# A change to a kernel

A Trainium2 kernel in raw Bass. Each change is traced through the code before it is run; then its result is given, and at the end why.

## The inputs

From the reference program:

~~~python
kernel_name = 'mk_sandwich_d1_jaxref_r8_143cb6'
~~~

The reference program's inputs, by name, type and shape:

~~~text
L0_attn_u: float32 [4, 1024, 256]
L0_attn_in_proj_kernel: float32 [256, 1288]
L0_attn_conv1d_weight: float32 [768, 4]
L0_attn_conv1d_bias: float32 [768]
L0_attn_dt_bias: float32 [8]
L0_attn_A_log: float32 [8]
L0_attn_D: float32 [8]
L0_attn_norm_weight: float32 [512]
L0_attn_out_proj_kernel: float32 [512, 256]
L0_ffn_gate_W_packed: int32 [2048, 128]
L0_ffn_gate_scales: float32 [2048, 8]
L0_ffn_up_W_packed: int32 [2048, 128]
L0_ffn_up_scales: float32 [2048, 8]
L0_ffn_down_W_packed: int32 [256, 1024]
L0_ffn_down_scales: float32 [256, 64]
~~~

## The kernel

This version passes the check below. Parts that the changes do not touch are left out, as marked.

~~~python
from contextlib import ExitStack
import numpy as np
import concourse.bass as bass
from concourse import mybir
ALU = mybir.AluOpType
ACT = mybir.ActivationFunctionType
F32 = mybir.dt.float32
F32R = mybir.dt.float32r
F16 = mybir.dt.float16
BF16 = mybir.dt.bfloat16
I32 = mybir.dt.int32
U8 = mybir.dt.uint8
P = 128
BATCH, SEQ, DM = 4, 1024, 256
HEADS, HD, DI, NSTATE, TAPS = 8, 64, 512, 128, 4
CONV = DI + 2 * NSTATE
ZX = 2 * DI + 2 * NSTATE + HEADS
XBC = DI + HEADS
MLP, SBLK = 2048, 32
EPS = 1e-5
BLK = 512
NBLK = BATCH * SEQ // BLK + 1
SUB = 256
CH = 128
KD = DM // P
KI = DI // P
CT = CONV // P
NT = MLP // P
TT = BLK // P
TINY = 1e-30
LOW_SIGN_HIGH_SIZE = (1 << 12) + (1 << 21)
HIGH_SIGN_LOW_SIZE = (1 << 24) + (1 << 9)
TOP = -(1 << 31)
CODE_SCALE = 2.0 ** 14
PIECE = 512
PIECES = MLP // PIECE
MATS = 3
PASSES = ((0, 0), (0, 1), (1, 0))
MAMBA_BANKS = dict(xt=("xt",), cs=("cs",), ip=("ip",), z=("z",), gb=("gb",),
                   xtr=("xtr",), yo=("yo",), yd=("yd",), st=("st",), yt=("yt",), out=("out",))
FFN_BANKS = dict(x1t=("x1t",), gu=("gate", "up"))
ORDER = {
# ... lines 43 to 53 left out
        silu:5 split:10< gelu:11< exps:1 split:11< decay_matrix:4 decay_matrix:5 decay_matrix:6 decay_matrix:7
        gb_copy:1 gelu:12< xn_split:0> split:12< gelu:13< yt_split:2 square:2 split:13< gelu:14< square:3
        yt_split:3 gelu:15< split:14< split:15< gate:0> x1_split:0 gate:1> dt_bias:0> taps:0> taps:1> x1_split:1
        taps:2>""",
    "dve": """
        decays:0 inter:0< inter:1< conv:1 inter:2< sums:0 conv:2 decay_sums:0 decay_sums:1 decay_sums:2 inter:3<
        xdt:0 stats1:1 gb_copy:0 decay_sums:3 decayed_products:0 xn:1 inter:4< yoff:0 ydiag:0 decayed_products:1
        state:0 inter:5< yt_split:0 inter:6< xdt:1 stats2:0 yoff:1 ln2:0 ydiag:1 xn_split:1 state:1 inter:7<
        yt_split:1 x1n:0 conv:3 inter:8< stats2:1 dt_bias:1 ln2:1 softplus:1 conv:4 inter:9< decays:1 inter:10<
        stats1:0> conv:5 sums:1 decay_sums:4 decay_sums:5 decay_sums:6 gb_copy:1 xn:0> inter:11< decay_sums:7
        decayed_products:2 decayed_products:3 xdt:2 inter:12< yoff:2 inter:13< xn_split:0> ydiag:2 state:2
        yt_split:2 xdt:3 stats2:2 yoff:3 ln2:2 ydiag:3 state:3 inter:14< x1n:1 yt_split:3 inter:15< x1n:2
        stats2:3 dt_bias:0> ln2:3 fin:0< x1n:3 x1_split:0 conv:0> x1_split:1 softplus:0> ln4:0<""",
    "pool": """
        split:0< split:1< split:2< xdt:0 split:3< stats1:1 yoff:0 split:4< split:5< split:6< stats2:0 xdt:1
        yoff:1 ln2:0 split:7< split:8< stats2:1 split:9< stats1:0> split:10< split:11< xdt:2 ln2:1 yoff:2
        split:12< split:13< xdt:3 stats2:2 yoff:3 ln2:2 split:14< split:15< stats2:3 ln2:3 fin:0<""",
}
FIRST = {
    "pe": """
        xt:1 ip:3 z:3 z:4 ip:4 ip:5 cs:1 z:5 ct:1 gb:1 yo:2 xtr:2 st:2 xt:0> yd:2 yt:2
        xtr:3 out:2 yo:3 yd:3 st:3 yt:3 out:3 z:0> z:1> ip:0> ip:1> x1t:1 ip:2> z:2> cs:0> gu:0 ct:0>         gu:1 gb:0> xtr:0> gu:2 dn:0 gu:3 yo:0> yd:0> st:0> dn:1 dn:2 yt:0> xtr:1> gu:4 gu:5
# ... lines 76 to 79 left out
    "act": """
# ... lines 81 to 85 left out
        silu:0> silu:1> silu:2> exps:0> split:0 decay_sums:0> decay_matrix:0> decay_sums:1> decay_matrix:1>
        gelu:1 split:1 gelu:2 gb_copy:0> split:2 decay_sums:2> decay_matrix:2> decay_sums:3> decay_matrix:3>
        gelu:3 square:0> split:3 yt_split:0> gelu:4 split:4 gelu:5 split:5 xn_split:1> gelu:6 yt_split:1>
        square:1> split:6 gelu:7 split:7 gelu:8 split:8 taps:3> gelu:9 gate:3> gate:4> dt_bias:1> taps:4>
        gelu:10 silu:3> split:9 taps:5> split:10 silu:4> gate:5> silu:5> decay_sums:4> decay_matrix:4>
        decay_sums:5> exps:1> decay_matrix:5> decay_sums:6> decay_matrix:6> decay_sums:7> decay_matrix:7>
        gelu:11 gelu:12 split:11 gb_copy:1> split:12 xn_split:0>> gelu:13 square:2> yt_split:2> split:13 gelu:14
        gelu:15 split:14 yt_split:3> x1_split:0> split:15 square:3> gate:0>> gate:1>> taps:0>> dt_bias:0>>
        x1_split:1> taps:1>> taps:2>>""",
    "dve": """
        stats1:1 xn:1 wi_split:0 wo_split:0 rates:0 dq:0 wo_lo:0 dq:1 scale:0 stats1:0> scale:1 xn:0> dq:2
        xn_split:1 scale:2 dl:1 dq:3 dq:4 scale:3 scale:4 dt_bias:1 dq:5 conv:3 dl:4 scale:5 softplus:1 conv:4
        decays:1 conv:5 sums:1 dq:6 dl:5 dq:7 dq:8 dq:9 dl:3 gb_copy:1 scale:6 decayed_products:2 xdt:2 yoff:2
        dl:2 decayed_products:3 ydiag:2 state:2 xn_split:0> scale:7 dq:10 xdt:3 yt_split:2 dl:0 dq:11 scale:8
        scale:9 yoff:3 stats2:2 ydiag:3 ln2:2 dl:7 yt_split:3 scale:10 state:3 stats2:3 scale:11 dt_bias:0>
        ln2:3 dl:6 x1n:2 x1n:3 conv:0> softplus:0> x1_split:1 conv:1> decays:0> conv:2> sums:0> dl:10 inter:0
        dl:8 dl:11 dl:9 gb_copy:0> inter:1 decayed_products:0> inter:2 xdt:0> yoff:0> ydiag:0> state:0> inter:3
        stats1:1> xdt:1> yt_split:0> xn:1> inter:4 decayed_products:1> inter:5 yoff:1> stats2:0> ydiag:1> ln2:0>
        yt_split:1> inter:6 state:1> xn_split:1> inter:7 inter:8 stats2:1> dt_bias:1> ln2:1> inter:9 conv:3>
        softplus:1> conv:4> inter:10 decays:1> conv:5> sums:1> stats1:0>> gb_copy:1> decayed_products:2> xn:0>>
        decayed_products:3> inter:11 xdt:2> inter:12 yoff:2> xn_split:0>> ydiag:2> state:2> inter:13 x1n:0>
        x1n:1> yt_split:2> inter:14 xdt:3> yoff:3> stats2:2> ydiag:3> ln2:2> yt_split:3> state:3> inter:15
        x1n:2> stats2:3> dt_bias:0>> ln2:3> x1_split:0> x1n:3> conv:0>> fin:0 x1_split:1> softplus:0>> ln4:0""",
    "pool": """
        stats1:1 wi_split:0 stats1:0> xdt:2 yoff:2 xdt:3 yoff:3 stats2:2 ln2:2 stats2:3 ln2:3 split:0 split:1
        xdt:0> split:2 yoff:0> split:3 stats1:1> xdt:1> split:4 yoff:1> split:5 stats2:0> split:6 split:7
        split:8 ln2:0> stats2:1> stats1:0>> split:9 split:10 xdt:2> yoff:2> split:11 split:12 ln2:1> split:13
        xdt:3> yoff:3> stats2:2> ln2:2> split:14 stats2:3> ln2:3> split:15 fin:0""",
}
LAST = {
    "pe": """
        gu:0< gu:1< gu:2< dn:0< gu:3< dn:1< gu:4< dn:2< gu:5< dn:3< gu:6< dn:4< gu:7< dn:5< gu:8< dn:6< gu:9< dn:7< gu:10< dn:8< gu:11< dn:9< gu:12< dn:10< gu:13< dn:11< gu:14< dn:12< gu:15< dn:13< dn:14< dn:15<""",
    "act": """
# ... lines 119 to 124 left out
SUMS_ON_ACT = ((0, 1), (1, 0), (1, 1))
# ... lines 126 to 133 left out
            steps[engine].append((name, int(k), whose[token[len(step):]]))
    return steps
ORDER, FIRST, LAST = parse(ORDER), parse(FIRST), parse(LAST)
PER_HALF = dict(stats1=1, xn=1, xt=1, xn_split=1, dt_bias=1, softplus=1, cs=1,
                decays=1, ct=1, sums=1, exps=1,
                decay_sums=4, decay_matrix=4, ip=3, taps=3, conv=3, silu=3, z=3, gate=3, gb=1, gb_copy=1,
                decayed_products=2, xtr=2, xdt=2, yo=2, yoff=2, yd=2, st=2, state=2, ydiag=2, square=2, yt=2,
                yt_split=2, out=2, stats2=2, ln2=2, x1n=2, x1t=1, x1_split=1)
AWAY = dict(before=-1, this=0, next=1, after=2)
def there(name, k, i):
    if not isinstance(i, int):
        return True
    if name in PER_HALF and (i, k // PER_HALF[name]) in ((0, 0), (NBLK - 1, 1)):
        return False
    return 0 <= i < NBLK
def tiles(f):
    if isinstance(f, int) and f in (0, NBLK - 1):
        return range(TT // 2, TT) if f == 0 else range(TT // 2)
    return range(TT)
def halves(f):
    return slice(tiles(f)[0] // 2, tiles(f)[-1] // 2 + 1)
def columns(f):
    return slice(CH * tiles(f)[0], CH * (tiles(f)[-1] + 1))
def iteration_steps(engine):
    return ORDER[engine]
def bank_uses(banks):
    return [(use, k, whose, name) for name, k, whose in iteration_steps("pe") for use in banks.get(name, ())]
def build(nc, u, in_proj, conv_w, conv_b, dt_bias_in, a_log, d_skip, norm_w, out_proj,
          packed, scales, out):
    ctx = ExitStack()
    with ctx:
        def sb(name, shape, dt=F32, stack=ctx):
            return stack.enter_context(nc.sbuf_tensor(name, shape, dt))
        def sem(name):
            return ctx.enter_context(nc.semaphore(name))
# ... lines 169 to 180 left out
        upto = sb("upto", [P, P])
# ... lines 182 to 193 left out
        xn = sb("xn", [P, 2, DM])
        xnt = sb("xnt", [P, 2, KD, SUB], F32R)
        raw = sb("raw", [P, 2, 2, SUB + TAPS - 1])
        hist = sb("hist", [P, CT, TAPS - 1])
        xc = sb("xc", [P, CT, SUB])
        sz = sb("sz", [P, 2, DI])
        xdt = sb("xdt", [P, DI])
        t1 = sb("t1", [P, DI])
        yg = sb("yg", [P, DI])
        state = sb("state", [P, DI])
        yt = sb("yt", [P, 2, KI, CH], F32R)
        da = sb("da", [P, CH])
        csr = sb("csr", [P, CH])
        ct_ = sb("ct_", [P, 3, 2 * HEADS])
        ex = sb("ex", [P, 2, 3, 2, HEADS])
# ... lines 209 to 238 left out
        lmat = sb("lmat", [P, 2, HEADS, CH])
        gb = sb("gb", [P, 4, CH])
        xdd = sb("xdd", [P, DI])
# ... lines 242 to 245 left out
        mb = [ctx.enter_context(nc.psum_tensor(f"mb{b}", [P, 512], F32)) for b in range(3)]
        fb = [ctx.enter_context(nc.psum_tensor(f"fb{b}", [P, 512], F32)) for b in range(3)]
        db = [ctx.enter_context(nc.psum_tensor(f"db{b}", [P, 512], F32)) for b in range(2)]
# ... lines 249 to 251 left out
        rows_spread = [sem(f"rows_spread{c}") for c in range(2)]
# ... lines 253 to 264 left out
        wi_z_ready = sem("wi_z_ready")
# ... lines 266 to 270 left out
        codes_ready = sem("codes_ready")
        piece_f32 = sem("piece_f32")
        piece_hi = sem("piece_hi")
        piece_lo = [sem(f"piece_lo{q}") for q in range(MATS * PIECES)]
        per_block = dict(
            var1=2, rstd1=2, xn=2, xt=2, xnt_hi=2, xnt=2, dt_read=2, spn=2, spe=2, softln=2, da=2,
            cs=2, ex=2, cs_read=2, ct=2, ct_read=2, sums=2, upto_s=8, lmat=8, ip=6, raw=6, tap=6, hin=6, conv=6, xc=6, hist=6,
            z=6, sz=6, gb=2, gm=2, gbs=2, m=4, xtr=4, xdt=4, skip=4, xdd=4, yo=4, t1=4, yd=4, st=4,
            decayed=4, yskip=4, ydiag=4, state=4, y=4, yt=4, ssq=4, yt_hi=4, yts=4, out=4,
            var2=4, rstd2=4, attn=4, x1=4, var3=4, rstd3=4, x1n=4,
            x1t=2, x1t_hi=2, x1ts=2, gate=NT, up=NT, gelu=NT, inter=NT, hi=NT, lo=NT, down=NT,
            var4=1, rstd4=1, d_read=1, outs=2,
            ln1_link=4, dt_link=12, conv_link=30, out_link=24, fin_link=3)
        s = {name: sem("s_" + name) for name in per_block}
        whole = ("gate", "up", "gelu", "inter", "hi", "lo", "down", "var4", "rstd4", "d_read", "fin_link")
        def count(name, i, k):
            absent = 0 if name in whole else per_block[name] // 2
            return i * per_block[name] - absent + (k + 1)
        def wait_before(eng, name, i, k):
            value = count(name, i, k)
            if not isinstance(value, int) or value > 0:
                eng.wait_ge(s[name], value)
# ... lines 293 to 296 left out
        m_bank = {use[:2]: mb[n % 3] for n, use in enumerate(m_uses)}
        f_bank = {use[:2]: fb[n % 3] for n, use in enumerate(f_uses)}
        def drive(eng, engine, do, prologue):
            def run(steps, i, par):
                for name, k, whose in steps:
                    away = AWAY[whose]
                    if there(name, k, i + away):
                        do[name](i + away, par if away % 2 == 0 else 1 - par, k)
            prologue()
            run(FIRST[engine], 0, 0)
            for i in range(2, NBLK):
                run(iteration_steps(engine), i, i % 2)
            run(LAST[engine], NBLK, 1)
        rows = nc.dram_tensor("rows", (2, 2 * HEADS, CH), F32, kind="Internal").ap()
        def halves_before(i, j):
            return 2 * i + j - 1
        u_v = u.rearrange("b (h c p) d -> (b h) p c d", c=2, p=P)
        o_v = out.rearrange("b (h c p) d -> (b h) p c d", c=2, p=P)
        def per_head(ap):
            return ap.rearrange("p (h q) -> p h q", h=HEADS)
        def spread_heads(ap):
            return ap.unsqueeze(2).broadcast_to([P, HEADS, HD])
        def weight_piece(mat, part, c0):
            if mat < 2:
                return (wg, wu)[mat][:, part, :, c0:c0 + PIECE].rearrange("p e (g n) -> p e g n", n=DM)
            n0 = 2 * (c0 // DM)
            return wd[:, part, n0:n0 + 2 * PIECE // DM, :].rearrange("p (g e) n -> p e g n", e=2)
        def flat(q, part, half):
            mat, c0 = q % MATS, q // MATS * PIECE
            if mat < 2:
                return (wg_raw, wu_raw)[mat][:, part, half, c0:c0 + PIECE]
            n0 = c0 // P + half * PIECE // DM
            return wd_raw[:, part, n0:n0 + PIECE // DM, :].rearrange("p g n -> p (g n)")
        def words(q):
            return flat(q, 0, 0).bitcast(I32)
        def scale_of(q):
            return flat(q, 0, 1)
        def spread_of(q):
            return flat(q, 1, 0).bitcast(I32)
        def piece(q, part):
            return weight_piece(q % MATS, part, q // MATS * PIECE)
        def product(q):
            mat, c0 = q % MATS, q // MATS * PIECE
            if mat < 2:
                return (wg_raw, wu_raw)[mat][:, 1, :, c0:c0 + PIECE].rearrange("p e (g n) -> p e g n", n=DM)
            n0 = 2 * (c0 // DM)
            return wd_raw[:, 1, n0:n0 + 2 * PIECE // DM, :].rearrange("p (g e) n -> p e g n", e=2)
        def by_half(ap, f):
            return ap[:, columns(f)].rearrange("p (h t) -> p h t", t=SUB)
        block = ctx.enter_context(nc.Block())
        @block.sync
        def _(sp):
            def load_x(i, j):
                src = u_v[bass.ds(i * 2 + (j - 1), 1)].rearrange("o p c d -> (o p) c d")
                sp.dma_start(xin[:, j, :, :], src).then_inc(x_loaded[j], 16)
            def next_x(i, j):
                if there("ln2", 2 * j + 1, i + 1) and (i, j) != (0, 0):
                    sp.wait_ge(s["attn"], count("attn", i, 2 * j + 1))
                    load_x(i + 1, j)
            def spread_rows(i, j):
                if not there("cs", j, i):
                    return
                n = halves_before(i, j)
                sp.wait_ge(s["cs_read"], count("cs_read", i, j))
                sp.dma_start(rows[n % 2], csr[0:2 * HEADS, :]).then_inc(rows_stored, 16)
                sp.wait_ge(rows_stored, 16 * n + 16)
                for c in range(2):
                    if n == 0:
                        sp.wait_ge(wi_ready, 2)
                        sp.wait_ge(wi_z_ready, 1)
                    else:
                        sp.wait_ge(s["yd"], count("yd", i, 2 * j + c - 2))
                    sp.dma_start(lmat[:, c, :, :].rearrange("p h l -> p (h l)"),
                                 rows[n % 2, HEADS * c:HEADS * c + HEADS, :].rearrange("h l -> (h l)").partition_broadcast(P)
                                 ).then_inc(rows_spread[c], 16)
            load_x(0, 1)
            wi_rows = in_proj.rearrange("(k p) n -> p k n", p=P)
            sp.dma_start(wi_raw[:, :, DI:], wi_rows[:, :, DI:]).then_inc(wi_loaded[0], 16)
            sp.dma_start(wi_raw[:, :, 0:DI], wi_rows[:, :, 0:DI]).then_inc(wi_loaded[1], 16)
            for q in range(MATS * PIECES):
                mat, c0 = q % MATS, q // MATS * PIECE
                if q == 0:
                    sp.dma_start(wo_raw[:], out_proj.rearrange("(k p) n -> p k n", p=P)).then_inc(wo_loaded, 16)
                if q == 2:
                    load_x(1, 0)
                sp.dma_start(words(q), packed[mat, :, c0:c0 + PIECE]).then_inc(words_loaded[q], 16)
                sp.dma_start(scale_of(q), scales[mat, :, c0:c0 + PIECE].unsqueeze(1)
                             .broadcast_to([8, SBLK // 2, PIECE])).then_inc(scales_loaded[q], 16)
            def store(f, par):
                for j in range(tiles(f)[0] // 2, tiles(f)[-1] // 2 + 1):
                    sp.wait_ge(s["outs"], count("outs", f, j))
                    dst = o_v[bass.ds(f * 2 + (j - 1), 1)].rearrange("o p c d -> (o p) c d")
                    sp.dma_start(dst, xb[:, par, 2 * j:2 * j + 2, :]).then_inc(out_stored, 16)
            for i in range(NBLK + 1):
                for j in range(2):
                    spread_rows(i, j)
                    next_x(i, j)
                if i > 0:
                    store(i - 1, (i - 1) % 2)
            sp.wait_ge(out_stored, 32 * (NBLK - 1))
        @block.gpsimd
        def _(pool):
            def consts():
                n = [0]
                def link(ins):
                    n[0] += 1
                    ins.then_inc(setup, 1)
                    pool.wait_ge(setup, n[0])
                link(pool.memset(ident[:], 0.0))
                pool.affine_select(out=ident[:], in_=ident[:], compare_op=ALU.not_equal, fill=1.0, base=0,
                                   pattern=[[-1, P]], channel_multiplier=1).then_inc(ident_ready, 1)
                pool.memset(neg_half[:], -0.5)
                pool.memset(state[:], 0.0)
                pool.memset(hist[:], 0.0)
                pool.memset(da[:], 0.0)
                link(pool.memset(upto[:], 1.0))
                pool.affine_select(out=upto[:], in_=upto[:], compare_op=ALU.is_ge, fill=0.0, base=0,
                                   pattern=[[1, P]], channel_multiplier=-1).then_inc(consts_ready, 1)
            def wi_split(i, par, _):
                pool.wait_ge(wi_hi, 3)
                pool.tensor_tensor(wi[:, 1, :, 0:DI], wi_raw[:, :, 0:DI], wi[:, 0, :, 0:DI].bitcast(F32),
                                   ALU.subtract).then_inc(wi_z_ready, 1)
            def rstd(name, dst, src, i, k):
                pool.wait_ge(s["var" + name], count("var" + name, i, k))
                pool.tensor_tensor(dst, src, neg_half[:, 0:src.shape[1]], ALU.pow).then_inc(s["rstd" + name], 1)
            def stats1(i, par, j):
                rstd("1", rs1[:], ve1[:], i, j)
            def xdt_(i, par, q):
                pool.wait_ge(s["ex"], count("ex", i, q // 2))
                pool.wait_ge(s["xdt"], count("xdt", i, q))
                pool.tensor_tensor(per_head(xdd[:]), per_head(xdt[:]), spread_heads(ex[:, q // 2, 1, q % 2, :]),
                                   ALU.mult).then_inc(s["xdd"], 1)
            def yoff(i, par, q):
                pool.wait_ge(s["yo"], count("yo", i, q))
                pool.tensor_tensor(per_head(state[:]), per_head(state[:]), spread_heads(ex[:, q // 2, 2, q % 2, :]),
                                   ALU.mult).then_inc(s["decayed"], 1)
                pool.wait_ge(s["t1"], count("t1", i, q))
                pool.tensor_tensor(yg[:], yg[:], t1[:], ALU.add).then_inc(s["yskip"], 1)
            def stats2(i, par, q):
                rstd("2", rs2[:], ve2[:], i, q)
            def ln2(i, par, q):
                rstd("3", rs3[:, q:q + 1], ve3[:], i, q)
            def split(f, par, n):
                pool.wait_ge(s["hi"], count("hi", f, n))
                hs = halves(f)
                pool.tensor_tensor(hl[:, hs, n % 2, 1, :], hid[:, hs, n % 2, :], hl[:, hs, n % 2, 0, :].bitcast(F32),
                                   ALU.subtract).then_inc(s["lo"], 1)
            def fin(f, par, _):
                at = slice(tiles(f)[0], tiles(f)[-1] + 1)
                rstd("4", rs4[:, at], ve4[:, at], f, 0)
            drive(pool, "pool", dict(wi_split=wi_split, stats1=stats1, stats2=stats2, xdt=xdt_, yoff=yoff, ln2=ln2, split=split, fin=fin), consts)
        @block.scalar
        def _(act):
            def wi_split(i, par, _):
                act.wait_ge(wi_loaded[0], 16)
                act.activation(wi[:, 0, :, XBC:], wi_raw[:, :, DI:DI + CONV], ACT.Copy).then_inc(wi_hi, 1)
                act.activation(wi[:, 0, :, DI:XBC], wi_raw[:, :, DI + CONV:], ACT.Copy).then_inc(wi_hi, 1)
            def wi_z(i, par, _):
                act.wait_ge(wi_loaded[1], 16)
                act.activation(wi[:, 0, :, 0:DI], wi_raw[:, :, 0:DI], ACT.Copy).then_inc(wi_hi, 1)
            def rates(i, par, _):
                act.preload_act_table_set("natural_log_exp_and_others")
                act.wait_ge(small_loaded, 96)
                act.activation(a_neg[:], a_neg[:], ACT.Exp).then_inc(a_exp, 1)
            def wo_split(i, par, _):
                act.wait_ge(wo_scaled, 1)
                act.activation(wo[:, 0, :, :], wo_raw[:], ACT.Copy).then_inc(wo_hi, 1)
            def xn_split(i, par, j):
                act.wait_ge(s["xt"], count("xt", i, j))
                act.activation(xnt[:, 0, :, :], m_bank["xt", j][:], ACT.Copy).then_inc(s["xnt_hi"], 1)
            def dt_bias(i, par, j):
                act.preload_act_table_set("natural_log_exp_and_others")
                act.wait_ge(s["spn"], count("spn", i, j))
                act.activation(spe[:], spn[:], ACT.Exp).then_inc(s["spe"], 1)
                act.wait_ge(s["spe"], count("spe", i, j))
                act.activation(spl[:], spe[:], ACT.Ln, bias=1.0).then_inc(s["softln"], 1)
            def exps(i, par, j):
                act.wait_ge(s["sums"], count("sums", i, j))
                act.activation(ex[:, j].rearrange("p a c h -> p (a c h)"), ct_[:].rearrange("p a n -> p (a n)"),
                               ACT.Exp).then_inc(s["ex"], 1)
            def decay_sums(i, par, k):
                c, h0 = k // 2 % 2, 4 * (k % 2)
                act.wait_ge(s["sums"], count("sums", i, k // 4))
                for h in range(4):
                    r = HEADS * c + h0 + h
                    last = act.activation(lmat[:, c, h0 + h, :], lmat[:, c, h0 + h, :], ACT.Relu,
                                          bias=ct_[:, 0, r:r + 1], scale=-1.0)
                last.then_inc(s["upto_s"], 1)
            def decay_matrix(i, par, k):
                c, h = k // 2 % 2, k % 2
                act.wait_ge(s["upto_s"], count("upto_s", i, k))
                part = lmat[:, c, 4 * h:4 * h + 4, :].rearrange("p h l -> p (h l)")
                sign = -1.0 if isinstance(i, int) and (i, k // 4) in SUMS_ON_ACT else 1.0
                act.activation(part, part, ACT.Exp, scale=sign).then_inc(s["lmat"], 1)
            def taps(i, par, k):
                j, pr = k // 3, k % 3
                act.wait_ge(s["ip"], count("ip", i, k))
                wait_before(act, "hist", i, k - 2)
                ps = m_bank["ip", k][:].rearrange("p (two t) -> p two t", two=2)
                act.activation(raw[:, k % 2, :, TAPS - 1:], ps, ACT.Copy).then_inc(s["raw"], 1)
                for e in range(2):
                    ct = 2 * pr + e
                    last = act.activation(xc[:, ct, :], ps[:, e, :], ACT.Identity, bias=cb[:, ct:ct + 1],
                                          scale=cw[:, ct, TAPS - 1:TAPS])
                last.then_inc(s["tap"], 1)
            def silu(i, par, k):
                pr = k % 3
                act.wait_ge(s["conv"], count("conv", i, k))
                act.activation(xc[:, 2 * pr:2 * pr + 2, :], xc[:, 2 * pr:2 * pr + 2, :], ACT.Silu).then_inc(s["xc"], 1)
            def gate(i, par, q):
                j, part = q // 3, q % 3
                act.wait_ge(s["z"], count("z", i, q))
                if part < 2:
                    act.wait_ge(s["dt_read"], count("dt_read", i, j))
                    act.activation(sz[:, part, SUB:], m_bank["z", q][:, 0:SUB], ACT.Silu).then_inc(s["sz"], 1)
                else:
                    act.activation(sz[:, :, 0:SUB], m_bank["z", q][:].rearrange("p (c n) -> p c n", c=2),
                                   ACT.Silu).then_inc(s["sz"], 1)
            def gb_copy(i, par, j):
                act.wait_ge(s["gm"], count("gm", i, j))
                act.activation(gb[:, 2:4, :].rearrange("p a l -> p (a l)"), m_bank["gb", j][:, SUB:],
                               ACT.Copy).then_inc(s["gbs"], 1)
            def square(i, par, q):
                act.wait_ge(s["y"], count("y", i, q))
                act.activation(t1[:], yg[:], ACT.Square, accum_out=ssq[:, q:q + 1]).then_inc(s["ssq"], 1)
            def yt_split(i, par, q):
                act.wait_ge(s["yt"], count("yt", i, q))
                act.activation(yt[:, 0, :, :].rearrange("p k t -> p (k t)"), m_bank["yt", q][:],
                               ACT.Copy).then_inc(s["yt_hi"], 1)
            def x1_split(f, par, j):
                act.wait_ge(s["x1t"], count("x1t", f, j))
                if isinstance(f, int) and f == 1 and j == 0:
                    for q in range(MATS * PIECES):
                        act.wait_ge(piece_lo[q], 1)
                act.activation(x1t[:, j, 0, :, :], f_bank["x1t", j][:].rearrange("p (k t) -> p k t", k=KD),
                               ACT.Copy).then_inc(s["x1t_hi"], 1)
            def gelu(f, par, n):
                act.wait_ge(s["gate"], count("gate", f, n))
                wait_before(act, "lo", f, n - 2)
                act.activation(hid[:, halves(f), n % 2, :], by_half(f_bank["gate", n], f),
                               ACT.Gelu_apprx_tanh).then_inc(s["gelu"], 1)
            def split(f, par, n):
                act.wait_ge(s["inter"], count("inter", f, n))
                wait_before(act, "down", f, n - 2)
                act.activation(hl[:, halves(f), n % 2, 0, :], hid[:, halves(f), n % 2, :], ACT.Copy).then_inc(s["hi"], 1)
            def dq(i, par, q):
                code = words(q).bitcast(U8).rearrange("p (n b) -> p b n", b=4)[:, 0, :]
                act.wait_ge(words_loaded[q], 16)
                act.activation(spread_of(q), code, ACT.Copy, scale=float(LOW_SIGN_HIGH_SIZE)).then_inc(spread_out, 1)
                act.activation(words(q), code, ACT.Copy, scale=float(HIGH_SIGN_LOW_SIZE),
                               bias=float(TOP)).then_inc(spread_out, 1)
            def dl(i, par, q):
                act.wait_ge(piece_f32, q + 1)
                act.activation(piece(q, 0), product(q), ACT.Copy).then_inc(piece_hi, 1)
            def loads():
                for dst, src in ((cw, conv_w), (cb, conv_b), (nw, norm_w)):
                    act.dma_start(dst[:], src).then_inc(small_loaded, 16)
                for dst, src in ((dtb, dt_bias_in), (a_neg, a_log), (dsk, d_skip)):
                    act.dma_start(dst[:], src.partition_broadcast(P)).then_inc(small_loaded, 16)
# ... lines 556 to 560 left out
        def _(dve):
            def link(name, i, k, ins):
                ins.then_inc(s[name], 1)
                dve.wait_ge(s[name], count(name, i, k))
            def before_aggr(name, i, k, ins):
                link(name, i, k, ins)
                dve.memset(pause[:], 0.0)
            def wi_split(i, par, _):
                dve.wait_ge(wi_hi, 1)
                dve.tensor_tensor(wi[:, 1, :, XBC:], wi_raw[:, :, DI:DI + CONV],
                                  wi[:, 0, :, XBC:].bitcast(F32), ALU.subtract).then_inc(wi_ready, 1)
                dve.wait_ge(wi_hi, 2)
                dve.tensor_tensor(wi[:, 1, :, DI:XBC], wi_raw[:, :, DI + CONV:], wi[:, 0, :, DI:XBC].bitcast(F32),
                                  ALU.subtract).then_inc(wi_ready, 1)
            def rates(i, par, _):
                dve.wait_ge(a_exp, 1)
                dve.tensor_scalar(a_neg[:], a_neg[:], -1.0, None, ALU.mult).then_inc(a_ready, 1)
                dve.wait_ge(a_ready, 1)
                dve.wait_ge(consts_ready, 1)
            def wo_split(i, par, _):
                dve.wait_ge(wo_loaded, 16)
                dve.wait_ge(small_loaded, 96)
                for k in range(KI):
                    last = dve.tensor_scalar(wo_raw[:, k, :], wo_raw[:, k, :], nw[:, k:k + 1], None, ALU.mult)
                last.then_inc(wo_scaled, 1)
            def wo_lo(i, par, _):
                dve.wait_ge(wo_hi, 1)
                dve.tensor_tensor(wo[:, 1, :, :], wo_raw[:], wo[:, 0, :, :].bitcast(F32),
                                  ALU.subtract).then_inc(wo_ready, 1)
# ... lines 590 to 607 left out
            def xn_split(i, par, j):
                dve.wait_ge(s["xnt_hi"], count("xnt_hi", i, j))
                dve.tensor_tensor(xnt[:, 1, :, :], m_bank["xt", j][:].rearrange("p (k t) -> p k t", k=KD),
                                  xnt[:, 0, :, :].bitcast(F32), ALU.subtract).then_inc(s["xnt"], 1)
# ... lines 612 to 635 left out
            def decays(i, par, j):
                dve.wait_ge(s["cs"], count("cs", i, j))
                wait_before(dve, "ct", i, j - 1)
                if halves_before(i, j) > 0:
                    dve.wait_ge(rows_stored, 16 * halves_before(i, j))
                dve.tensor_copy(csr[:], m_bank["cs", j][:, 0:CH]).then_inc(s["cs_read"], 1)
            def sums(i, par, j):
                wait_before(dve, "ex", i, j - 1)
                wait_before(dve, "upto_s", i, 4 * j - 1)
                dve.wait_ge(s["ct"], count("ct", i, j))
                dve.tensor_copy(ct_[:, 0, :], m_bank["cs", j][:, CH:CH + 2 * HEADS]).then_inc(s["ct_read"], 1)
                for c in range(2):
                    dve.wait_ge(rows_spread[c], 16 * halves_before(i, j) + 16)
                dve.tensor_copy(ct_[:, 2, :].rearrange("p (c h) -> p c h", c=2), lmat[:, :, :, CH - 1])
                dve.wait_ge(s["ct_read"], count("ct_read", i, j))
                dve.tensor_tensor(ct_[:, 1, :].rearrange("p (c h) -> p c h", c=2), lmat[:, :, :, CH - 1],
                                  ct_[:, 0, :].rearrange("p (c h) -> p c h", c=2), ALU.subtract).then_inc(s["sums"], 1)
            def decay_sums(i, par, k):
                c, h0 = k // 2 % 2, 4 * (k % 2)
                dve.wait_ge(s["sums"], count("sums", i, k // 4))
                for h in range(4):
                    r = HEADS * c + h0 + h
                    last = dve.tensor_scalar(lmat[:, c, h0 + h, :], lmat[:, c, h0 + h, :],
                                             ct_[:, 0, r:r + 1], 0.0, ALU.subtract, ALU.min)
                last.then_inc(s["upto_s"], 1)
            def gb_copy(i, par, j):
                dve.wait_ge(s["gb"], count("gb", i, j))
                if isinstance(i, int) and i == 0:
                    dve.wait_ge(wi_z_ready, 1)
                dve.tensor_tensor(gb[:, 0:2, :], m_bank["gb", j][:, 0:SUB].rearrange("p (c l) -> p c l", c=2),
                                  upto[:].unsqueeze(1).broadcast_to([P, 2, CH]), ALU.mult).then_inc(s["gm"], 1)
            def conv(i, par, k):
                pr, slot = k % 3, k % 2
                pair = slice(2 * pr, 2 * pr + 2)
                wait_before(dve, "hist", i, k - 2)
                dve.tensor_copy(raw[:, slot, :, 0:TAPS - 1], hist[:, pair, :]).then_inc(s["hin"], 1)
                dve.wait_ge(s["hin"], count("hin", i, k))
                dve.wait_ge(s["tap"], count("tap", i, k))
                at = {}
                for r, tap in enumerate((2, 1, 0)):
                    for e in range(2):
                        ct = 2 * pr + e
                        if e in at:
                            dve.wait_ge(s["conv_link"], count("conv_link", i, at[e]))
                        ins = dve.scalar_tensor_tensor(out=xc[:, ct, :], in0=raw[:, slot, e, tap:tap + SUB],
                                                       scalar=cw[:, ct, tap:tap + 1], in1=xc[:, ct, :],
                                                       op0=ALU.mult, op1=ALU.add)
                        at[e] = 5 * k + 2 * r + e
                        ins.then_inc(s["conv_link"] if 2 * r + e < 5 else s["conv"], 1)
                dve.wait_ge(s["conv"], count("conv", i, k))
                if par == 0 and k < 3:
                    last = dve.memset(hist[:, pair, :], 0.0)
                else:
                    last = dve.tensor_copy(hist[:, pair, :], raw[:, slot, :, SUB:SUB + TAPS - 1])
                last.then_inc(s["hist"], 1)
            def decayed_products(i, par, q):
                c = q % 2
                dve.wait_ge(s["lmat"], count("lmat", i, 2 * q + 1))
                dve.wait_ge(s["gm"], count("gm", i, q // 2))
                dve.tensor_tensor(lmat[:, c, :, :], lmat[:, c, :, :],
                                  gb[:, c, :].unsqueeze(1).broadcast_to([P, HEADS, CH]), ALU.mult).then_inc(s["m"], 1)
            def xdt_(i, par, q):
                c = q % 2
                ps = per_head(m_bank["xtr", q][:])
                wait_before(dve, "ssq", i, q - 1)
                dve.wait_ge(s["xtr"], count("xtr", i, q))
                dve.tensor_tensor(per_head(xdt[:]), ps, spread_heads(dt_[:, q // 2, 8 * c:8 * c + 8]), ALU.mult).then_inc(s["xdt"], 1)
                dve.tensor_tensor(per_head(yg[:]), ps, spread_heads(dsk[:]), ALU.mult).then_inc(s["skip"], 1)
            def yoff(i, par, q):
                c = q % 2
                dve.wait_ge(s["ex"], count("ex", i, q // 2))
                dve.wait_ge(s["yo"], count("yo", i, q))
                dve.tensor_tensor(per_head(t1[:]), per_head(m_bank["yo", q][:]), spread_heads(ex[:, q // 2, 0, c, :]),
                                  ALU.mult).then_inc(s["t1"], 1)
            def state_(i, par, q):
                dve.wait_ge(s["decayed"], count("decayed", i, q))
                dve.wait_ge(s["st"], count("st", i, q))
                if par == 0 and q == 1:
                    dve.memset(state[:], 0.0).then_inc(s["state"], 1)
                else:
                    dve.tensor_tensor(state[:], m_bank["st", q][:], state[:], ALU.add).then_inc(s["state"], 1)
# ... lines 717 to 719 left out
                dve.tensor_tensor(yg[:], m_bank["yd", q][:], yg[:], ALU.add).then_inc(s["ydiag"], 1)
# ... lines 721 to 723 left out
            def yt_split(i, par, q):
                dve.wait_ge(s["yt_hi"], count("yt_hi", i, q))
                dve.tensor_tensor(yt[:, 1, :, :].rearrange("p k t -> p (k t)"), m_bank["yt", q][:],
                                  yt[:, 0, :, :].rearrange("p k t -> p (k t)").bitcast(F32),
                                  ALU.subtract).then_inc(s["yts"], 1)
# ... lines 729 to 752 left out
            def x1n_(f, par, t):
                dve.wait_ge(s["rstd3"], count("rstd3", f, t))
                dve.wait_ge(s["x1"], count("x1", f, t))
                wait_before(dve, "x1t", f, t // 2 - 1)
                dve.tensor_scalar(x1n[:, t % 2, :, :], xb[:, par, t, :].rearrange("p (n two) -> p two n", two=2),
                                  mv3[:, t, 0:1], rs3[:, t:t + 1], ALU.subtract, ALU.mult).then_inc(s["x1n"], 1)
            def x1_split(f, par, j):
                dve.wait_ge(s["x1t_hi"], count("x1t_hi", f, j))
                dve.tensor_tensor(x1t[:, j, 1, :, :], f_bank["x1t", j][:].rearrange("p (k t) -> p k t", k=KD),
                                  x1t[:, j, 0, :, :].bitcast(F32), ALU.subtract).then_inc(s["x1ts"], 1)
            def inter(f, par, n):
                dve.wait_ge(s["gelu"], count("gelu", f, n))
                dve.wait_ge(s["up"], count("up", f, n))
                dve.tensor_tensor(hid[:, halves(f), n % 2, :], by_half(f_bank["up", n], f), hid[:, halves(f), n % 2, :],
                                  ALU.mult).then_inc(s["inter"], 1)
            def fin(f, par, _):
                at = slice(tiles(f)[0], tiles(f)[-1] + 1)
                dve.wait_ge(s["down"], count("down", f, NT - 1))
                for t in tiles(f):
                    last = dve.bn_stats(st4[:, t, :], db[t // 2][:, t % 2 * DM:t % 2 * DM + DM])
                before_aggr("fin_link", f, 0, last)
                for t in tiles(f):
                    last = dve.bn_aggr(mv4[:, t, :], st4[:, t, :])
                link("fin_link", f, 1, last)
                dve.tensor_scalar(ve4[:, at], mv4[:, at, 1], EPS * CODE_SCALE ** -2, None, ALU.add).then_inc(s["var4"], 1)
# ... lines 778 to 792 left out
            def dq(i, par, q):
# ... lines 794 to 797 left out
                dve.scalar_tensor_tensor(out=w, in0=w, scalar=TOP + 0x0E00, in1=spread, op0=ALU.bitwise_and,
                                         op1=ALU.bitwise_xor).then_inc(codes_ready, 1)
            def scale(i, par, q):
                dve.wait_ge(codes_ready, q + 1)
                dve.wait_ge(scales_loaded[q], 16)
# ... lines 803 to 806 left out
                last.then_inc(piece_f32, 1)
            def dl(i, par, q):
                dve.wait_ge(piece_hi, q + 1)
                dve.tensor_tensor(piece(q, 1), product(q), piece(q, 0).bitcast(F32),
                                  ALU.subtract).then_inc(piece_lo[q], 1)
            drive(dve, "dve", dict(stats1=stats1, xn=xn_, xn_split=xn_split, dt_bias=dt_bias, softplus=softplus, decays=decays, sums=sums, decay_sums=decay_sums,
                            conv=conv, gb_copy=gb_copy,
                            decayed_products=decayed_products, xdt=xdt_, yoff=yoff, state=state_, ydiag=ydiag,
                            yt_split=yt_split, stats2=stats2, ln2=ln2, x1n=x1n_, x1_split=x1_split, inter=inter, fin=fin, ln4=ln4, dq=dq, scale=scale,
                            dl=dl, wi_split=wi_split, rates=rates, wo_split=wo_split, wo_lo=wo_lo), lambda: None)
        @block.tensor
        def _(pe):
            def bank_read(uses, use, i):
# ... lines 820 to 830 left out
            def split_matmul(ps, lhs, rhs, nk, start=True, stop=True, check=False):
                todo = [(a, b, k) for k in range(nk) for a, b in PASSES]
                for n, (a, b, k) in enumerate(todo):
                    last = pe.matmul(ps, lhs(a, k), rhs(b, k), start=start and n == 0,
                                     stop=stop and n == len(todo) - 1, skip_group_check=check)
                return last
            def piece_read(f, n, mat):
                if isinstance(f, int) and f == 0 and n % (PIECE // P) == 0:
                    q = n // (PIECE // P) * MATS + mat
                    pe.wait_ge(piece_lo[q], 1)
            def identity():
                pe.wait_ge(ident_ready, 1)
# ... lines 843 to 869 left out
            def ct(i, par, j):
                pe.wait_ge(s["cs_read"], count("cs_read", i, j))
                pe.matmul(m_bank["cs", j][:, CH:CH + 2 * HEADS], csr[:], ident[:, 0:2 * HEADS], start=True,
                          stop=True).then_inc(s["ct"], 1)
# ... lines 874 to 899 left out
            def xtr(i, par, q):
                c = q % 2
                bank_read(m_uses, ("xtr", q), i)
                for k in range(KI):
                    last = pe.transpose(m_bank["xtr", q][:, P * k:P * k + P], xc[:, k, CH * c:CH * c + CH], ident[:])
                last.then_inc(s["xtr"], 1)
            def yo(i, par, q):
                c = q % 2
                wait_before(pe, "state", i, q - 1)
                bank_read(m_uses, ("yo", q), i)
                pe.matmul(m_bank["yo", q][:], xc[:, 5, CH * c:CH * c + CH], state[:], start=True,
                          stop=True).then_inc(s["yo"], 1)
# ... lines 912 to 929 left out
            def yt_(i, par, q):
                pe.wait_ge(s["y"], count("y", i, q))
                bank_read(m_uses, ("yt", q), i)
                for k in range(KI):
                    last = pe.transpose(m_bank["yt", q][:, CH * k:CH * k + CH], yg[:, P * k:P * k + P], ident[:])
                last.then_inc(s["yt"], 1)
# ... lines 936 to 971 left out
def kernel(**inputs):
# ... lines 973 to 977 left out
    def columns(a):
        return a.reshape(8, 128, 2, -1).transpose(3, 0, 2, 1).reshape(a.shape[1], -1)
    def down_words(a):
        return a.T.reshape(8, 128, 256).transpose(1, 0, 2).reshape(128, -1)
    def down_scales(a):
        return a.T.reshape(8, 8, 256).transpose(1, 0, 2).reshape(8, -1)
# ... lines 984 to 998 left out
    args = [nc.dram_tensor(k, v.shape, _mybir.dt.from_np(v.dtype), kind="ExternalInput").ap() for k, v in arrays.items()]
    args.append(nc.dram_tensor("out_0", (BATCH, SEQ, DM), F32, kind="ExternalOutput").ap())
# ... lines 1001 to 1004 left out
~~~

## The check

Each version is built for the chip and then run in the instruction-level simulator with its race detector on. The run must end, and the outputs must be finite and agree with the reference within bounds. A version can fail by a data race, a semaphore race, a deadlock, NaN or inf, wrong values, a read of memory that it has not written, or a refusal by the build. The simulator fills memory that was never written with NaN and refuses most reads of bytes that still belong to an earlier tile.

## Change 1, to the kernel above

~~~diff
--- before.py
+++ after.py
@@ -28,6 +28,7 @@
 NT = MLP // P
 TT = BLK // P
 TINY = 1e-30
+FAR = -1e30
 LOW_SIGN_HIGH_SIZE = (1 << 12) + (1 << 21)
 HIGH_SIGN_LOW_SIZE = (1 << 24) + (1 << 9)
 TOP = -(1 << 31)
@@ -57,16 +58,16 @@
         taps:2>""",
     "dve": """
         decays:0 inter:0< inter:1< conv:1 inter:2< sums:0 conv:2 decay_sums:0 decay_sums:1 decay_sums:2 inter:3<
-        xdt:0 stats1:1 gb_copy:0 decay_sums:3 decayed_products:0 xn:1 inter:4< yoff:0 ydiag:0 decayed_products:1
+        xdt:0 stats1:1 decay_sums:3 decayed_products:0 xn:1 inter:4< yoff:0 ydiag:0 decayed_products:1
         state:0 inter:5< yt_split:0 inter:6< xdt:1 stats2:0 yoff:1 ln2:0 ydiag:1 xn_split:1 state:1 inter:7<
         yt_split:1 x1n:0 conv:3 inter:8< stats2:1 dt_bias:1 ln2:1 softplus:1 conv:4 inter:9< decays:1 inter:10<
-        stats1:0> conv:5 sums:1 decay_sums:4 decay_sums:5 decay_sums:6 gb_copy:1 xn:0> inter:11< decay_sums:7
+        stats1:0> conv:5 sums:1 decay_sums:4 decay_sums:5 decay_sums:6 xn:0> inter:11< decay_sums:7
         decayed_products:2 decayed_products:3 xdt:2 inter:12< yoff:2 inter:13< xn_split:0> ydiag:2 state:2
         yt_split:2 xdt:3 stats2:2 yoff:3 ln2:2 ydiag:3 state:3 inter:14< x1n:1 yt_split:3 inter:15< x1n:2
         stats2:3 dt_bias:0> ln2:3 fin:0< x1n:3 x1_split:0 conv:0> x1_split:1 softplus:0> ln4:0<""",
     "pool": """
-        split:0< split:1< split:2< xdt:0 split:3< stats1:1 yoff:0 split:4< split:5< split:6< stats2:0 xdt:1
-        yoff:1 ln2:0 split:7< split:8< stats2:1 split:9< stats1:0> split:10< split:11< xdt:2 ln2:1 yoff:2
+        split:0< mask:0 mask:1 split:1< split:2< xdt:0 split:3< stats1:1 yoff:0 split:4< split:5< split:6< stats2:0 xdt:1
+        yoff:1 ln2:0 split:7< split:8< stats2:1 split:9< stats1:0> mask:2 mask:3 split:10< split:11< xdt:2 ln2:1 yoff:2
         split:12< split:13< xdt:3 stats2:2 yoff:3 ln2:2 split:14< split:15< stats2:3 ln2:3 fin:0<""",
 }
 FIRST = {
@@ -95,21 +96,21 @@
     "dve": """
         stats1:1 xn:1 wi_split:0 wo_split:0 rates:0 dq:0 wo_lo:0 dq:1 scale:0 stats1:0> scale:1 xn:0> dq:2
         xn_split:1 scale:2 dl:1 dq:3 dq:4 scale:3 scale:4 dt_bias:1 dq:5 conv:3 dl:4 scale:5 softplus:1 conv:4
-        decays:1 conv:5 sums:1 dq:6 dl:5 dq:7 dq:8 dq:9 dl:3 gb_copy:1 scale:6 decayed_products:2 xdt:2 yoff:2
+        decays:1 conv:5 sums:1 dq:6 dl:5 dq:7 dq:8 dq:9 dl:3 scale:6 decayed_products:2 xdt:2 yoff:2
         dl:2 decayed_products:3 ydiag:2 state:2 xn_split:0> scale:7 dq:10 xdt:3 yt_split:2 dl:0 dq:11 scale:8
         scale:9 yoff:3 stats2:2 ydiag:3 ln2:2 dl:7 yt_split:3 scale:10 state:3 stats2:3 scale:11 dt_bias:0>
         ln2:3 dl:6 x1n:2 x1n:3 conv:0> softplus:0> x1_split:1 conv:1> decays:0> conv:2> sums:0> dl:10 inter:0
-        dl:8 dl:11 dl:9 gb_copy:0> inter:1 decayed_products:0> inter:2 xdt:0> yoff:0> ydiag:0> state:0> inter:3
+        dl:8 dl:11 dl:9 inter:1 decayed_products:0> inter:2 xdt:0> yoff:0> ydiag:0> state:0> inter:3
         stats1:1> xdt:1> yt_split:0> xn:1> inter:4 decayed_products:1> inter:5 yoff:1> stats2:0> ydiag:1> ln2:0>
         yt_split:1> inter:6 state:1> xn_split:1> inter:7 inter:8 stats2:1> dt_bias:1> ln2:1> inter:9 conv:3>
-        softplus:1> conv:4> inter:10 decays:1> conv:5> sums:1> stats1:0>> gb_copy:1> decayed_products:2> xn:0>>
+        softplus:1> conv:4> inter:10 decays:1> conv:5> sums:1> stats1:0>> decayed_products:2> xn:0>>
         decayed_products:3> inter:11 xdt:2> inter:12 yoff:2> xn_split:0>> ydiag:2> state:2> inter:13 x1n:0>
         x1n:1> yt_split:2> inter:14 xdt:3> yoff:3> stats2:2> ydiag:3> ln2:2> yt_split:3> state:3> inter:15
         x1n:2> stats2:3> dt_bias:0>> ln2:3> x1_split:0> x1n:3> conv:0>> fin:0 x1_split:1> softplus:0>> ln4:0""",
     "pool": """
-        stats1:1 wi_split:0 stats1:0> xdt:2 yoff:2 xdt:3 yoff:3 stats2:2 ln2:2 stats2:3 ln2:3 split:0 split:1
+        stats1:1 wi_split:0 stats1:0> mask:2 mask:3 xdt:2 yoff:2 xdt:3 yoff:3 stats2:2 ln2:2 stats2:3 ln2:3 split:0 mask:0> mask:1> split:1
         xdt:0> split:2 yoff:0> split:3 stats1:1> xdt:1> split:4 yoff:1> split:5 stats2:0> split:6 split:7
-        split:8 ln2:0> stats2:1> stats1:0>> split:9 split:10 xdt:2> yoff:2> split:11 split:12 ln2:1> split:13
+        split:8 ln2:0> stats2:1> stats1:0>> split:9 mask:2> mask:3> split:10 xdt:2> yoff:2> split:11 split:12 ln2:1> split:13
         xdt:3> yoff:3> stats2:2> ln2:2> split:14 stats2:3> ln2:3> split:15 fin:0""",
 }
 LAST = {
@@ -137,7 +138,7 @@
 PER_HALF = dict(stats1=1, xn=1, xt=1, xn_split=1, dt_bias=1, softplus=1, cs=1,
                 decays=1, ct=1, sums=1, exps=1,
                 decay_sums=4, decay_matrix=4, ip=3, taps=3, conv=3, silu=3, z=3, gate=3, gb=1, gb_copy=1,
-                decayed_products=2, xtr=2, xdt=2, yo=2, yoff=2, yd=2, st=2, state=2, ydiag=2, square=2, yt=2,
+                decayed_products=2, mask=2, xtr=2, xdt=2, yo=2, yoff=2, yd=2, st=2, state=2, ydiag=2, square=2, yt=2,
                 yt_split=2, out=2, stats2=2, ln2=2, x1n=2, x1t=1, x1_split=1)
 AWAY = dict(before=-1, this=0, next=1, after=2)
 def there(name, k, i):
@@ -274,8 +275,8 @@
         piece_lo = [sem(f"piece_lo{q}") for q in range(MATS * PIECES)]
         per_block = dict(
             var1=2, rstd1=2, xn=2, xt=2, xnt_hi=2, xnt=2, dt_read=2, spn=2, spe=2, softln=2, da=2,
-            cs=2, ex=2, cs_read=2, ct=2, ct_read=2, sums=2, upto_s=8, lmat=8, ip=6, raw=6, tap=6, hin=6, conv=6, xc=6, hist=6,
-            z=6, sz=6, gb=2, gm=2, gbs=2, m=4, xtr=4, xdt=4, skip=4, xdd=4, yo=4, t1=4, yd=4, st=4,
+            cs=2, ex=2, cs_read=2, ct=2, ct_read=2, sums=2, masked=4, upto_s=8, lmat=8, ip=6, raw=6, tap=6, hin=6, conv=6, xc=6, hist=6,
+            z=6, sz=6, gb=2, gbs=2, m=4, xtr=4, xdt=4, skip=4, xdd=4, yo=4, t1=4, yd=4, st=4,
             decayed=4, yskip=4, ydiag=4, state=4, y=4, yt=4, ssq=4, yt_hi=4, yts=4, out=4,
             var2=4, rstd2=4, attn=4, x1=4, var3=4, rstd3=4, x1n=4,
             x1t=2, x1t_hi=2, x1ts=2, gate=NT, up=NT, gelu=NT, inter=NT, hi=NT, lo=NT, down=NT,
@@ -426,6 +427,12 @@
                 pool.wait_ge(s["xdt"], count("xdt", i, q))
                 pool.tensor_tensor(per_head(xdd[:]), per_head(xdt[:]), spread_heads(ex[:, q // 2, 1, q % 2, :]),
                                    ALU.mult).then_inc(s["xdd"], 1)
+            def mask(i, par, q):
+                c = q % 2
+                pool.wait_ge(rows_spread[c], 16 * halves_before(i, q // 2) + 16)
+                pool.affine_select(out=lmat[:, c, :, 0:CH - 1], in_=lmat[:, c, :, 0:CH - 1], compare_op=ALU.is_ge,
+                                   fill=FAR, base=0, pattern=[[0, HEADS], [1, CH - 1]],
+                                   channel_multiplier=-1).then_inc(s["masked"], 1)
             def yoff(i, par, q):
                 pool.wait_ge(s["yo"], count("yo", i, q))
                 pool.tensor_tensor(per_head(state[:]), per_head(state[:]), spread_heads(ex[:, q // 2, 2, q % 2, :]),
@@ -444,7 +451,7 @@
             def fin(f, par, _):
                 at = slice(tiles(f)[0], tiles(f)[-1] + 1)
                 rstd("4", rs4[:, at], ve4[:, at], f, 0)
-            drive(pool, "pool", dict(wi_split=wi_split, stats1=stats1, stats2=stats2, xdt=xdt_, yoff=yoff, ln2=ln2, split=split, fin=fin), consts)
+            drive(pool, "pool", dict(wi_split=wi_split, stats1=stats1, stats2=stats2, mask=mask, xdt=xdt_, yoff=yoff, ln2=ln2, split=split, fin=fin), consts)
         @block.scalar
         def _(act):
             def wi_split(i, par, _):
@@ -477,6 +484,7 @@
             def decay_sums(i, par, k):
                 c, h0 = k // 2 % 2, 4 * (k % 2)
                 act.wait_ge(s["sums"], count("sums", i, k // 4))
+                act.wait_ge(s["masked"], count("masked", i, k // 2))
                 for h in range(4):
                     r = HEADS * c + h0 + h
                     last = act.activation(lmat[:, c, h0 + h, :], lmat[:, c, h0 + h, :], ACT.Relu,
@@ -513,9 +521,11 @@
                     act.activation(sz[:, :, 0:SUB], m_bank["z", q][:].rearrange("p (c n) -> p c n", c=2),
                                    ACT.Silu).then_inc(s["sz"], 1)
             def gb_copy(i, par, j):
-                act.wait_ge(s["gm"], count("gm", i, j))
-                act.activation(gb[:, 2:4, :].rearrange("p a l -> p (a l)"), m_bank["gb", j][:, SUB:],
-                               ACT.Copy).then_inc(s["gbs"], 1)
+                act.wait_ge(s["gb"], count("gb", i, j))
+                if isinstance(i, int) and i == 0:
+                    act.wait_ge(wi_z_ready, 1)
+                wait_before(act, "m", i, 2 * j - 1)
+                act.activation(gb[:].rearrange("p a l -> p (a l)"), m_bank["gb", j][:], ACT.Copy).then_inc(s["gbs"], 1)
             def square(i, par, q):
                 act.wait_ge(s["y"], count("y", i, q))
                 act.activation(t1[:], yg[:], ACT.Square, accum_out=ssq[:, q:q + 1]).then_inc(s["ssq"], 1)
@@ -653,17 +663,11 @@
             def decay_sums(i, par, k):
                 c, h0 = k // 2 % 2, 4 * (k % 2)
                 dve.wait_ge(s["sums"], count("sums", i, k // 4))
-                for h in range(4):
-                    r = HEADS * c + h0 + h
-                    last = dve.tensor_scalar(lmat[:, c, h0 + h, :], lmat[:, c, h0 + h, :],
-                                             ct_[:, 0, r:r + 1], 0.0, ALU.subtract, ALU.min)
-                last.then_inc(s["upto_s"], 1)
-            def gb_copy(i, par, j):
-                dve.wait_ge(s["gb"], count("gb", i, j))
-                if isinstance(i, int) and i == 0:
-                    dve.wait_ge(wi_z_ready, 1)
-                dve.tensor_tensor(gb[:, 0:2, :], m_bank["gb", j][:, 0:SUB].rearrange("p (c l) -> p c l", c=2),
-                                  upto[:].unsqueeze(1).broadcast_to([P, 2, CH]), ALU.mult).then_inc(s["gm"], 1)
+                r = HEADS * c + h0
+                dve.wait_ge(s["masked"], count("masked", i, k // 2))
+                dve.tensor_tensor(lmat[:, c, h0:h0 + 4, :], lmat[:, c, h0:h0 + 4, :],
+                                  ct_[:, 0, r:r + 4].unsqueeze(2).broadcast_to([P, 4, CH]),
+                                  ALU.subtract).then_inc(s["upto_s"], 1)
             def conv(i, par, k):
                 pr, slot = k % 3, k % 2
                 pair = slice(2 * pr, 2 * pr + 2)
@@ -691,7 +695,7 @@
             def decayed_products(i, par, q):
                 c = q % 2
                 dve.wait_ge(s["lmat"], count("lmat", i, 2 * q + 1))
-                dve.wait_ge(s["gm"], count("gm", i, q // 2))
+                dve.wait_ge(s["gbs"], count("gbs", i, q // 2))
                 dve.tensor_tensor(lmat[:, c, :, :], lmat[:, c, :, :],
                                   gb[:, c, :].unsqueeze(1).broadcast_to([P, HEADS, CH]), ALU.mult).then_inc(s["m"], 1)
             def xdt_(i, par, q):
@@ -810,7 +814,7 @@
                 dve.tensor_tensor(piece(q, 1), product(q), piece(q, 0).bitcast(F32),
                                   ALU.subtract).then_inc(piece_lo[q], 1)
             drive(dve, "dve", dict(stats1=stats1, xn=xn_, xn_split=xn_split, dt_bias=dt_bias, softplus=softplus, decays=decays, sums=sums, decay_sums=decay_sums,
-                            conv=conv, gb_copy=gb_copy,
+                            conv=conv,
                             decayed_products=decayed_products, xdt=xdt_, yoff=yoff, state=state_, ydiag=ydiag,
                             yt_split=yt_split, stats2=stats2, ln2=ln2, x1n=x1n_, x1_split=x1_split, inter=inter, fin=fin, ln4=ln4, dq=dq, scale=scale,
                             dl=dl, wi_split=wi_split, rates=rates, wo_split=wo_split, wo_lo=wo_lo), lambda: None)
~~~

### Trace

1. The diff, in order.
 - New constant `FAR = -1e30`.
 - ORDER "dve" loses `gb_copy:0` and `gb_copy:1`. ORDER "pool" gains `mask:0..3`.
 - FIRST "dve" loses `gb_copy:1`, `gb_copy:0>` and `gb_copy:1>`. FIRST "pool" gains the masks. FIRST "act" is not edited.
 - PER_HALF gains `mask=2`. per_block gains `masked=4` and loses `gm`.
 - New Pool step `mask` writes `lmat[:, c, :, 0:CH - 1]`, waits on `rows_spread[c]` and increments `masked`.
 - ACT and DVE `decay_sums` wait on `masked`. The DVE form becomes one subtract without the clamp.
 - ACT `gb_copy` copies all four quarters of the bank to `gb` and waits on `gb`, `wi_z_ready` and `m`. DVE `gb_copy` is removed.
 - DVE `decayed_products` waits on `gbs` in place of `gm`.

2. The value of the mask. With base 0, multiplier -1 and pattern `[0, HEADS], [1, CH - 1]`, an element is kept when l - p >= 0. Column 127 needs no mask, since p <= 127. For l < p the word is -1e30. On DVE, -1e30 minus a small sum stays -1e30, and `Exp` with scale 1 gives 0. On ACT, `Relu(ct + 1e30)` is 1e30, and `Exp` with scale -1 gives 0. For l >= p the difference is a decay sum, expected at or below 0. The values agree with the former multiply by `upto`, and both stay finite.

3. Does `mask` clash with DVE `sums`, which reads `lmat[:, :, :, CH - 1]`? The mask covers columns 0 to 126 and the read covers column 127, so the bytes are disjoint. Operands are fp32 in SBUF, which Pool may access.

4. Can the wait on `rows_spread[c]` be met by a later DMA? For n = 0 the value is 16. The next spread into the same c waits on `yd`, which follows products, `lmat`, `upto_s` and then `masked`. The Pool wait therefore precedes the next increment. Counts for `masked`: (0, q=2) gives 0 - 2 + 3 = 1, (0,3) gives 2, (1,0) gives 3. DVE or ACT `decay_sums` k = 4 at i = 0 asks `count("masked", 0, 2)` = 1, and k = 6 asks 2. These match.

5. `gb` as a destination. The quarters 0 and 1 were last read by `decayed_products` of the preceding half. `wait_before(act, "m", i, 2 * j - 1)` gives for (0,1) 0 - 2 + 2 = 0, so no wait; for (1,0) 4 - 2 + 0 = 2, the second product of the preceding half; for (1,1) 4 - 2 + 2 = 4. That covers those quarters. Quarters 2 and 3 appear to be for `st`, whose body is left out. In FIRST, `st:3` stands before `gb:0>` on PE, and matmuls complete in program order, so the wait on `gb` covers that one. The steady PE order is left out.

6. At i = 0 the former DVE copy stood behind DVE `wi_split`. ACT now waits `wi_z_ready` and `gb`. On PE `gb:1` follows `cs:1`, whose operand descends from the dt columns of `wi`; the exact waits are in left-out lines. `bank_read` is partly left out, so whether it names `gm` cannot be settled here.

7. The removed `gm` wait changes who feeds DVE. Formerly `decayed_products` waited on `gm`, incremented by DVE itself in the step `gb_copy` placed just before it. It now waits on `gbs`, which ACT increments at ACT's own place in its list. Does each ACT `gb_copy` come early enough, given that the ACT lists are unchanged?
 - Block 1, half 0: ACT has `gelu:1 split:1 gelu:2 gb_copy:0> split:2`. DVE has `inter:1 decayed_products:0> inter:2`. The split before the copy needs only `inter:1`, already issued. `gelu:2` needs `gate` 2 from PE and `lo` of split 0; neither stands behind this product. This place is sound.
 - Steady, half 1: ACT has `split:11< decay_matrix:4 ... decay_matrix:7 gb_copy:1 gelu:12<`. DVE has `inter:11< decay_sums:7 decayed_products:2`. `inter:11<` precedes the product, so this place is sound too. The ACT place of `gb_copy:0` is left out.
 - Block 1, half 1, in FIRST: ACT has `gelu:11 gelu:12 split:11 gb_copy:1> split:12`. DVE now has `sums:1> stats1:0>> decayed_products:2> xn:0>> decayed_products:3> inter:11`. Here the split before the copy is number 11, while `inter:11` stands after the product.

8. The last place with numbers. `decayed_products(1, par, 2)` runs `dve.wait_ge(s["gbs"], count("gbs", 1, 1))`, which is 2 - 1 + 2 = 3. Increments of `gbs` are one each from `gb_copy` at (0,1), (1,0) and (1,1). `there` drops (0,0), so the third comes only from `gb_copy:1>`.
 ACT reaches that step only after `split(0, par, 11)`, which runs `act.wait_ge(s["inter"], count("inter", 0, 11))`. `inter` is in `whole`, so the value is 12. DVE has issued `inter:0` to `inter:10` by then, which is 11 increments. The twelfth is from `inter:11`, behind `decayed_products:2>` in DVE's list.

9. Could the cycle be broken by another producer or by a skipped step? `inter` is incremented only in DVE `inter`. `split` is not in PER_HALF and i = 0 is within range, so `there` keeps it. `decayed_products` (1, 2) gives the pair (1, 1), which is kept. A wait blocks its own engine's list. In the older code ACT also sat at `split:11`, but DVE passed the product on its own `gm` and reached `inter:11`. With the new wait, ACT waits on DVE's twelfth `inter`, and DVE waits on ACT's third `gbs`. Nothing visible resolves this.

10. Does something stop the run earlier for certain? Pool reaches `mask:2> mask:3>` after `stats1:0>>` and `split:9`. DVE `stats1:0>>` precedes the blocked product, and ACT `split:9` needs `inter:9`, so the masks run. The first block's product waits for `gbs` = 1, from ACT `gb_copy:1`, whose place is left out. No visible race or wrong value comes first.

11. Weighing: mask values, mask counts and the visible reuse of `gb` hold. The circular wait in the opening list is fixed by program order on two engines and occurs on every schedule. The forecast is that the run stops with DVE at `gbs` >= 3 and ACT at `inter` >= 12, a deadlock.

Verdict before the run: it deadlocks (chance of passing: 3 in 100).

### Result

The version deadlocked.

~~~text
DeadlockException: Deadlock detected!
simulate(): machine quiescent with 37 timeline(s) still parked — deadlock:
  core 0 I-109: parked on SemWait { wait: SyncWait { sync_type: semaphore, id: 214, ant_name: Some("s_attn"), wait_mode: sem_ge_imm, wait_value: Some(6), wait_reg: None }, receive_overhead_ns: 0 }
  core 0 I-1469: parked on SemWait { wait: SyncWait { sync_type: semaphore, id: 225, ant_name: Some("s_inter"), wait_mode: sem_ge_imm, wait_value: Some(12), wait_reg: None }, receive_overhead_ns: 4 }
  core 0 I-3702: parked on SemWait { wait: SyncWait { sync_type: semaphore, id: 192, ant_name: Some("s_gbs"), wait_mode: sem_ge_imm, wait_value: Some(3), wait_reg: None }, receive_overhead_ns: 7 }
  core 0 I-370: parked on SemWait { wait: SyncWait { sync_type: semaphore, id: 195, ant_name: Some("s_xdt"), wait_mode: sem_ge_imm, wait_value: Some(5), wait_reg: None }, receive_overhead_ns: 35 }
[cut]
~~~

## Trying a fix

Step 8 of the trace found this cycle: ACT's `split:11` is the line parked at `s_inter` 12, and DVE's `decayed_products:2>` is the one at `s_gbs` 3. One repair is to let ACT issue `gb_copy:1>` before that split. The message is cut.

~~~diff
--- before.py
+++ after.py
@@ -91,5 +91,5 @@
         gelu:10 silu:3> split:9 taps:5> split:10 silu:4> gate:5> silu:5> decay_sums:4> decay_matrix:4>
         decay_sums:5> exps:1> decay_matrix:5> decay_sums:6> decay_matrix:6> decay_sums:7> decay_matrix:7>
-        gelu:11 gelu:12 split:11 gb_copy:1> split:12 xn_split:0>> gelu:13 square:2> yt_split:2> split:13 gelu:14
+        gelu:11 gelu:12 gb_copy:1> split:11 split:12 xn_split:0>> gelu:13 square:2> yt_split:2> split:13 gelu:14
         gelu:15 split:14 yt_split:3> x1_split:0> split:15 square:3> gate:0>> gate:1>> taps:0>> dt_bias:0>>
         x1_split:1> taps:1>> taps:2>>""",
~~~

ACT had passed `gelu:12` when it parked, so the moved copy is reached. Its `m` wait is 4, met by `decayed_products:1>`. The old DVE copy needed the same `gb` before `inter:11`, so PE should supply it. No count changes. The main risk is ACT's left-out steady place of `gb_copy:0`: behind `split:4<` it would close a like cycle with `inter:4<`. Left-out readers of `gb` are a smaller risk. Chance of passing: 77 in 100.

The patched version passed the check.

The run confirms that the cycle is gone and that no second fault was behind it; the patched version was not run on a chip. The patch cures the fault and changes no wait or count. It gives up only the old place of the copy: `split:11` now stands behind the copy's waits on `gb` and `m`. The forecast's risk at the steady `gb_copy:0` rested on left-out lines, and the pass rules it out. No other printed place needs mending.

## Why change 1 failed

The rule comes from the code: each engine runs its list in program order, and a wait holds everything behind it. The same ACT order stood in the passing kernel. There DVE's own `gb_copy:1>` raised `gm`, so DVE passed the product and reached `inter:11`. A chip would hang too; the Trainium skill's page on debugging hangs names unsatisfiable semaphore waits as a cause.

The trace in hindsight. Steps 7 and 8 decided it, by laying ACT's list beside DVE's and counting both waits. Step 7's words that the DVE `gb_copy` was placed just before the product hold only at `gb_copy:1> decayed_products:2>`; at the other places other steps stand between the two, such as `inter:1` in `gb_copy:0> inter:1 decayed_products:0>`. The cycle does not depend on this.

Step 6, and the steady PE order in step 5, rested on left-out lines, and "appear to be for `st`" in step 5 was a guess. Step 10 left the place of block 0's `gb_copy:1` open. The first result settles it: DVE parks at 3, so the waits for 1 and 2 were met. It also confirms that Pool got past `mask:2> mask:3>` and `split:10`, since `xdt:2>` is parked at count 4 - 2 + 3 = 5.

Step 7 left the steady place of `gb_copy:0` open. The patched version passed with that place unchanged, so it closes no cycle. The pass also bears out the mask values and the reuse of `gb`, which the first run ended too early to check in full.

To carry over. When a product moves from the waiting engine to another engine, lay the two in-order step lists side by side, opening list included, and check that no step ahead of the new producer waits, directly or through a third engine, on something the consumer issues only after its own wait.
